# A change to a kernel

A Trainium2 kernel in raw Bass. Each change is traced through the code before it is run; then its result is given, and at the end why.

## The inputs

From the reference program:

~~~python
kernel_name = 'mk_gnn_resnorm_d1_gnn_r16_466f2a'
~~~

The reference program's inputs, by name, type and shape:

~~~text
x: float32 [3125, 128]
src: int32 [100000]
dst: int32 [100000]
edge_type_5: int32 [100000]
L0_gnn_W_Q: float32 [5, 8, 128, 16]
L0_gnn_W_K: float32 [5, 8, 128, 16]
L0_gnn_W_V: float32 [5, 8, 128, 16]
L0_gnn_attn_bias: float32 [5, 8]
L0_gnn_out_proj_w: float32 [128, 128]
L0_gnn_out_proj_b: float32 [128]
L0_gnn_ln_gamma: float32 [128]
L0_gnn_ln_beta: float32 [128]
~~~

## The kernel

This version passes the check below. Parts that the changes do not touch are left out, as marked.

~~~python
import concourse.bass as bass
from concourse import mybir
from contextlib import ExitStack
N = 3125
E = 100000
R = 5
H = 8
D = 16
C = 128
NB = 25
NQ = 196
HQ = 98
NT = 4 * NQ
KEYS = N * R
DUP_ROW = KEYS + 128
ROWS = 16128
QW = C + H
AW = C + H
NEG = -1.0e9
FAR = -1.0e30
EPS = 1e-5
SPAN = 24
SLOTS = 64
LC = H + 1
LAG = 23
KR = 27
OR = 25
PF = 3
SEEK = 250
POOL = 10304
TURNS = (3, 6, 9, 13, 16)
EARLY = (17, 18, 19, 20)
NORMS = (5, 6, 7, 13, 14)
FETCH = 2
F32 = mybir.dt.float32
BF16 = mybir.dt.bfloat16
I32 = mybir.dt.int32
U32 = mybir.dt.uint32
ALU = mybir.AluOpType
ACT = mybir.ActivationFunctionType
AX = mybir.AxisListType
def first_quad(b):
    return max(8 * b - 2, 0)
def last_quad(b):
    return min(8 * b + 9, NQ - 1)
def last_block(q):
    return min((16 * q + 58) // 128, NB - 1)
class Own:
    def __init__(self, sems, inc, per):
        self.sems = sems
        self.inc = inc
        self.per = per
    def wait(self, eng, turn):
        n = len(self.sems)
        if n == 1:
            eng.wait_ge(self.sems[0], (turn + 1) * (self.inc * self.per))
        else:
            eng.wait_ge(self.sems[turn % n], (turn // n + 1) * self.inc * self.per)
    def wait_all(self, eng, times):
        for t in range(max(times - len(self.sems), 0), times):
            self.wait(eng, t)
    def end(self, ins, i):
        sem = self.sems[0] if len(self.sems) == 1 else self.sems[i % len(self.sems)]
        for one in ins if isinstance(ins, list) else [ins]:
            one.then_inc(sem, self.inc)
class Counted:
    def __init__(self, sem, per):
        self.sem = sem
        self.per = per
        self.values = []
    def wait(self, eng, turn):
        eng.wait_ge(self.sem, self.values[turn])
    def wait_all(self, eng, times):
        self.wait(eng, times - 1)
    def end(self, ins, i):
        for one in ins if isinstance(ins, list) else [ins]:
            one.then_inc(self.sem, 1)
class Queues:
    def __init__(self, nc, ctx, parent=None):
        self.nc = nc
        self.ctx = ctx
        self.parent = parent
        self.steps = dict(parent.steps) if parent else {}
        names = ("scalar", "vector", "gpsimd", "tensor")
        self.tick = parent.tick if parent else ctx.enter_context(nc.semaphore("tick"))
        self.counts = parent.counts if parent else {k: ctx.enter_context(nc.semaphore("n_" + k)) for k in names}
        self.count = {}
        self.lists = {"sync": [], "scalar": [], "vector": [], "gpsimd": [], "tensor": []}
    def step(self, eng, name, inc, rolled):
        if name in self.steps:
            return
        inc, n, per = (*inc, 1)[:3] if isinstance(inc, tuple) else (inc, 1, 1)
        if inc == 1 and not rolled:
            self.steps[name] = Counted(self.counts[eng], per)
        else:
            self.steps[name] = Own([self.ctx.enter_context(self.nc.semaphore(f"s_{name}_{k}")) for k in range(n)],
                                   inc, per)
    def loop(self, count, body, rolled):
        for eng, name, inc, _, _ in body:
            self.step(eng, name, inc, rolled)
        for key in self.lists:
            mine = [b for b in body if b[0] == key]
            if not mine:
                continue
            if rolled:
                self.lists[key].append((None, mine, count))
            else:
                for i in range(count):
                    for _, name, inc, after, emit in mine:
                        fixed = [a if len(a) == 3 else (a[0], i + a[1]) for a in after]
                        self.lists[key].append((i, name, fixed, lambda e, i=i, emit=emit: emit(e, i)))
    def once(self, eng, name, inc, after, emit):
        self.step(eng, name, inc, False)
        self.lists[eng].append((-1, name, after, lambda e: emit(e, 0)))
    def at(self, eng, name, inc, turn, after, emit):
        self.step(eng, name, inc, False)
        self.lists[eng].append((turn, name, after, emit))
    def number(self):
        self.count = dict(self.parent.count) if self.parent else dict.fromkeys(self.lists, 0)
        for key, entries in self.lists.items():
            for turn, name, *_ in entries:
                if turn is not None and isinstance(self.steps[name], Counted):
                    one = self.steps[name]
                    self.count[key] += one.per
                    assert turn in (-1, len(one.values)), (name, turn, len(one.values))
                    one.values.append(self.count[key])
    def turn(self, eng, mine, i, key):
        for _, name, _, after, emit in mine:
            for a in after:
                if len(a) == 3:
                    self.steps[a[0]].wait_all(eng, a[2])
                elif a[1] == 0 or not isinstance(i, int) or i + a[1] >= 0:
                    self.steps[a[0]].wait(eng, i + a[1])
            if key == "gpsimd":
                eng.sem_inc(self.tick, 1)
            self.steps[name].end(emit(eng, i), i)
    def emit(self, key, eng):
        for entry in self.lists[key]:
            if entry[0] is None:
                _, mine, count = entry
                self.turn(eng, mine, 0, key)
                with eng.Fori(1, count) as i:
                    self.turn(eng, mine, i, key)
                continue
            turn, name, after, emit = entry
            for a in after:
                if len(a) == 3:
                    self.steps[a[0]].wait_all(eng, a[2])
                elif a[1] >= 0:
                    self.steps[a[0]].wait(eng, a[1])
            self.steps[name].end(emit(eng), max(turn, 0))
class Region:
    def __init__(self, ap):
        self.ap = ap
        self.off = 0
    def take(self, shape, dt=F32, parts=128):
        n = 1
        for k in shape:
            n *= k
        words = n if dt not in (BF16,) else (n + 1) // 2
        a = self.ap[0:parts, self.off:self.off + words]
        self.off += words
        if dt != F32:
            a = a.bitcast(dt)
        names = "abcde"[:len(shape)]
        if len(shape) > 1:
            a = a.rearrange(f"p ({' '.join(names)}) -> p {' '.join(names)}",
                            **{m: k for m, k in zip(names, shape)})
        return a
def build(nc, x, src, dst, typ, wqs, wk, wv, bias, wo, bo, gamma, beta, out):
    ctx = ExitStack()
    with ctx:
        def sb(name, shape, dt=F32):
            return ctx.enter_context(nc.sbuf_tensor(name, shape, dt))
        def ps(name, shape, dt=F32):
            return ctx.enter_context(nc.psum_tensor(name, shape, dt))
        KV = nc.dram_tensor("KVtab", [NB * 640, 2 * C], F32).ap()
        QT = nc.dram_tensor("Qtab", [NB * 640, QW], F32).ap()
        QF = nc.dram_tensor("Qfast", [NB * 640, 3 * C], BF16).ap()
        MX = nc.dram_tensor("MXtab", [ROWS, H], F32).ap()
        ACC = nc.dram_tensor("ACCtab", [ROWS, AW], F32).ap()
        CT = nc.dram_tensor("Ctab", [NB * 640, 48], BF16).ap()
        LB = [nc.dram_tensor(f"Ltab{b}", [(last_quad(b) - first_quad(b) + 1) * 512, LC], F32).ap() for b in range(NB)]
# ... lines 184 to 187 left out
        aggT = sb("aggT", [128, NB * 128 + 32])
        hb = sb("hb", [128, 10, C])
        keyf = sb("keyf", [128, NT])
        kvi = sb("kvi", [128, NT], U32)
        relk = sb("relk", [128, NT], BF16)
        reln = sb("reln", [128, NT], BF16)
        woT = sb("woT", [128, C])
        bb = sb("bb", [128, R, H])
        bob = sb("bob", [128, C])
        gab = sb("gab", [128, C])
# ... lines 198 to 204 left out
        strel = sb("strel", [128, NB], U32)
        n0i = sb("n0i", [1, NQ], I32)
        kbi = sb("kbi", [1, NQ], I32)
        flag = sb("flag", [1, 1], I32)
        pp = [ps(f"pp{i}", [128, 512]) for i in range(8)]
        early = Region(pool[:, :])
        xT = early.take([NB * 128])
        W = early.take([2, R, C])
# ... lines 213 to 234 left out
        stf = temp.take([NB])
        n0f = temp.take([NQ])
        t4 = temp.take([NQ, 4])
        viol = temp.take([4], F32, HQ)
        v196 = temp.take([NQ])
        lim6 = temp.take([NQ])
        v25 = temp.take([2, NB])
        tot = temp.take([8])
# ... lines 243 to 252 left out
        once("gpsimd", "pid", 1, [], lambda e, i: e.iota(
            pid[:, :], [[0, 1]], base=0, channel_multiplier=1, allow_small_or_imprecise_dtypes=True))
        once("gpsimd", "nf", 1, [], lambda e, i: e.iota(
            nf[:, :], [[128, NB]], base=0, channel_multiplier=1, allow_small_or_imprecise_dtypes=True))
# ... lines 257 to 337 left out
        def turn(name, plane, need, before):
            for c in range(2):
                for j in range(4):
                    once("tensor", name, 1, [(need, None, 1), ("id", None, 1)] + before,
                         lambda e, i, c=c, j=j: e.transpose(
                             pp[6 + c][:, j * HQ:(j + 1) * HQ], plane[:, c, j:512:4], ident[0:HQ, 0:HQ]))
        def turned(c):
            return pp[6 + c][:, 0:4 * HQ].rearrange("p (j r) -> p r j", j=4)
        def place(t, c):
            return t[:, c * 4 * HQ:(c + 1) * 4 * HQ].rearrange("p (r j) -> p r j", j=4)
        def first_nodes():
            for c in range(2):
                once("tensor", "tn0", 1, [("fd", None, 1), ("id", None, 1)], lambda e, i, c=c: e.matmul(
                    pp[7][:, c * HQ:(c + 1) * HQ], fd[:, c, 0:1].broadcast_to([HQ, 128]), ident[0:HQ, 0:HQ],
                    start=True, stop=True))
# ... lines 353 to 380 left out
        def violations():
            once("tensor", "vt", 1, [("v1", None, 1), ("v2", None, 1), ("v3r", None, 1), ("ones", None, 1),
                                     ("keyf", None, 2)],
                 lambda e, i: e.matmul(pp[7][0:1, 256:260], ones[0:HQ, :], viol[:, :], start=True, stop=True))
# ... lines 385 to 412 left out
        def lift(e, b, out_, w, r0, r1):
            return e.matmul(out_, xT[:, b * 128:(b + 1) * 128],
                            w[:, r0:r1, :].rearrange("p r c -> p (r c)"), start=True, stop=True)
        def parts(ap):
            return ap.rearrange("p (r c) -> p r c", c=C)
        at = q.at
        def turn_x(b, before):
            P = pp[4 + b % 2][:, 256:384]
            at("tensor", "xt", 1, b, [("xl", None, 2), ("id", None, 1), ("pk2", b - 4), ("xtc", b - 2)],
               lambda e: e.transpose(P, xs[:, b, :], ident[:, :]))
            return lambda: at("scalar", "xtc", 1, b, [("xt", b)] + before, lambda e: e.activation(
                xT[:, b * 128:(b + 1) * 128], P, ACT.Copy))
        def early_q(b, part):
            P = pp[6]
# ... lines 427 to 527 left out
        def _(e):
            run("sync", e)
        @block.scalar
        def _(e):
            run("scalar", e)
        @block.vector
        def _(e):
            run("vector", e)
        @block.gpsimd
        def _(e):
            run("gpsimd", e)
        @block.tensor
        def _(e):
            run("tensor", e)
def general(q, pp, v):
    once, loop = q.once, q.loop
    KV, QT, MX, ACC = v["KV"], v["QT"], v["MX"], v["ACC"]
    keyf, kvi, ident, pid, aggT = (v[k] for k in ("keyf", "kvi", "ident", "pid", "aggT"))
    room = Region(v["ring"][:, :])
    def sb(name, shape, dt=F32):
        return room.take(shape[1:], dt)
# ... lines 549 to 566 left out
    L = sb("g_L", [128, NT * H])
# ... lines 568 to 575 left out
    X = sb("g_X", [128, H, 128])
    mx = sb("g_mx", [128, H])
    ex = sb("g_ex", [128, H])
    EV = sb("g_EV", [128, AW])
    up = sb("g_up", [128, AW])
    KR, LB0, LB1, TT = pp[0][:, 0:128], pp[1], pp[2], pp[3][:, 0:AW]
    at = bass.ds
    def gather(buf, tab, idx):
        return lambda e, i: e.indirect_dma_start(buf[:, :], None, tab, bass.IndirectOffsetOnAxis(idx[:, 0:1], 0))
    def scatter(buf, tab, idx):
        return lambda e, i: e.indirect_dma_start(tab, bass.IndirectOffsetOnAxis(idx[:, 0:1], 0), buf[:, :], None)
    def row_of(col):
        return lambda e, i: e.matmul(KR, col[:, 0:1].broadcast_to([128, 128]), ident[:, :], start=True, stop=True)
    def spread(e, i):
        for h in range(H):
            last = e.matmul((LB0, LB1)[h // 4][:, (h % 4) * 128:(h % 4 + 1) * 128],
                            lg[:, h:h + 1].broadcast_to([128, 128]), ident[:, :], start=True, stop=True)
        return last
# ... lines 594 to 650 left out
    loop(NT, [
# ... lines 652 to 675 left out
        ("gpsimd", "gsa", 16, [("bup", 0), ("bwi", 0), ("bga", 0)], scatter(up, ACC, wi)),
    ], True)
    ca = sb("c_a", [128, R, AW])
    cs = sb("c_s", [128, R, H])
    cg = sb("c_g", [128, C])
    loop(NB, [
# ... lines 682 to 684 left out
        ("vector", "ceps", 1, [("cld", 0), ("cmul", -1)], lambda e, b: e.tensor_scalar(
            cs[:, :, :], ca[:, :, C:AW], 1e-12, None, ALU.add)),
        ("vector", "crec", 1, [("ceps", 0)], lambda e, b: e.reciprocal(cs[:, :, :], cs[:, :, :])),
    ] + [
        ("vector", f"cm{r}", 1, [("crec", 0)], lambda e, b, r=r: e.tensor_tensor(
            ca[:, r, 0:C].rearrange("p (h d) -> p h d", d=D), ca[:, r, 0:C].rearrange("p (h d) -> p h d", d=D),
            cs[:, r, :, None].broadcast_to([128, H, D]), ALU.mult)) for r in range(R)
    ] + [
        ("vector", "cmul", 1, [(f"cm{r}", 0) for r in range(R)] + [("ctr", -1)], lambda e, b: e.tensor_reduce(
# ... lines 694 to 699 left out
def finish(q, pp, v):
# ... lines 701 to 703 left out
    res = room.take([NB, C])
    hb = room.take([2, C])
    st = room.take([2, 6])
    mv = room.take([2, 2])
    sd = room.take([2])
    epst = room.take([1])
    q.once("vector", "feps", 1, [], lambda e, i: e.memset(epst[:, :], EPS))
    def stats(p, src, before):
        return [
            ("vector", f"{p}bs", 1, before, lambda e, b: e.bn_stats(st[:, b % 2, :], src(b))),
            ("vector", f"{p}ba", 1, [(f"{p}bs", 0)], lambda e, b: e.bn_aggr(mv[:, b % 2, :], st[:, b % 2, :])),
            ("scalar", f"{p}sq", 1, [(f"{p}ba", 0), ("feps", None, 1)], lambda e, b: e.activation(
                sd[:, b % 2:b % 2 + 1], mv[:, b % 2, 1:2], ACT.Sqrt, bias=epst[:, 0:1])),
            ("vector", f"{p}rc", 1, [(f"{p}sq", 0)], lambda e, b: e.reciprocal(
                sd[:, b % 2:b % 2 + 1], sd[:, b % 2:b % 2 + 1])),
            ("vector", f"{p}nm", 1, [(f"{p}rc", 0)], lambda e, b: e.tensor_scalar(
                src(b), src(b), mv[:, b % 2, 0:1], sd[:, b % 2:b % 2 + 1], ALU.subtract, ALU.mult)),
        ]
    h = lambda b: hb[:, b % 2, :]
    body = [
        ("tensor", "fo", 1, [("agg", None, NB), ("fh0", -1)], lambda e, b: e.matmul(
            pp[6][:, 0:128], aggT[:, b * 128:(b + 1) * 128], woT[:, :], start=True, stop=True)),
        ("vector", "fh0", 1, [("fo", 0), ("fcp", -1)], lambda e, b: e.tensor_tensor(h(b), pp[6][:, 0:128], bob[:, :], ALU.add)),
        ("vector", "fh1", 1, [("fh0", 0)], lambda e, b: e.tensor_tensor(h(b), h(b), xs[:, b, :], ALU.add)),
    ] + stats("f", h, [("fh1", 0)]) + [
        ("vector", "fg", 1, [("fnm", 0)], lambda e, b: e.tensor_tensor(h(b), h(b), gab[:, :], ALU.mult)),
        ("vector", "fb", 1, [("fg", 0)], lambda e, b: e.tensor_tensor(h(b), h(b), beb[:, :], ALU.add)),
        ("vector", "fx", 1, [("fb", 0)], lambda e, b: e.tensor_tensor(h(b), h(b), xs[:, b, :], ALU.add)),
# ... lines 732 to 738 left out
def fast(q, pp, v):
    q.ends = []
    at = q.at
    ring, xs, aggT, hb, keyf, kvi, relk, reln = (
        v[k] for k in ("ring", "xs", "aggT", "hb", "keyf", "kvi", "relk", "reln"))
    woT, bb, bob, gab, beb, identb, nk, io32, strel, n0i, kbi = (
        v[k] for k in ("woT", "bb", "bob", "gab", "beb", "identb", "nk", "io32", "strel", "n0i", "kbi"))
    wq, ident = v["wq"], v["ident"]
    negb = v["negb"]
# ... lines 748 to 752 left out
    X = room.take([2, H, SLOTS])
# ... lines 754 to 762 left out
    LR = sb("LR", [128, KR, 4, LC])
    lwin = sb("lwin", [128, SLOTS * LC])
    pen = sb("pen", [128, 2, SLOTS])
    mxs = sb("mxs", [128, R, H])
    m2 = sb("m2", [128, R, H])
    sm = sb("sm", [128, R, H])
    c16 = sb("c16", [128, R, 16])
    cres = sb("cres", [128, R, 16])
    cst = sb("cst", [128, R, 3, 16], BF16)
# ... lines 772 to 774 left out
    one = sb("one", [128, 1])
    epst = sb("epst", [128, 1])
    st = sb("st", [128, 2, 6])
    mv = sb("mv", [128, 2, 10, 2])
    sd = sb("sd", [128, 2, 10])
    at("vector", "npid", 1, 0, [("pid", None, 1)], lambda e: e.tensor_scalar(
        npid[:, :], pid[:, :], -1.0, None, ALU.mult))
    at("vector", "one", 1, 0, [], lambda e: e.memset(one[:, :], 1.0))
    at("vector", "eps", 1, 0, [], lambda e: e.memset(epst[:, :], EPS))
    at("vector", "az", 1, 0, [], lambda e: e.memset(aggT[:, :], 0.0))
    regs = {}
    def values(e, key, table, what, k):
        if k % 8 == 0 or (key, what) not in regs:
            base = k - k % 8
            n = min(8, NQ - base)
            if (key, what) not in regs:
                regs[key, what] = [e.alloc_register(f"{what}{m}") for m in range(8)]
            e.load(regs[key, what][:n], table[0:1, base:base + n])
        top = (N - 1) * (5 if table is kbi else 1)
        return e.snap(regs[key, what][k % 8], min_val=0, max_val=top)
    def gathers(k):
        def emit(e):
            return [e.indirect_dma_start(
                kv[:, k % KR, j, :], None, KV, bass.IndirectOffsetOnAxis(kvi[:, 4 * k + j:4 * k + j + 1], 0))
                for j in range(4)]
        at("gpsimd", "kv", (16, 6, 4), k, [("tabk", None, NB), ("woT", None, 1), ("av", k - KR), ("prod", k - KR), ("kv", k - 6)]
           , emit)
    def spread(k):
        def emit(e):
            for j in range(4):
                last = e.matmul(pp[0][:, j * C:(j + 1) * C],
                                relk[:, 4 * k + j:4 * k + j + 1].broadcast_to([128, 128]), identb[:, :],
                                start=True, stop=True)
            return last
        at("tensor", "bc", 1, k, [("relk", None, 1), ("idb", None, 1), ("pk0", None, NB), ("abs", k - 1)], emit)
        at("scalar", "abs", 1, k, [("bc", k), ("npid", 0), ("oh", k - 1), ("tabk", None, NB)],
           lambda e: e.activation(ab[:, :], pp[0][:, :], ACT.Abs, bias=npid[:, 0:1]))
        at("scalar", "oh", 1, k, [("abs", k), ("one", 0), ("ce", k - OR)],
           lambda e: e.activation(ohr[:, k % OR, :], ab[:, :], ACT.Relu, bias=one[:, 0:1], scale=-1.0))
    def load_q(k):
        at("sync", "qw", (16, 3), k, [("tp", None, 2), ("tq", max(last_block(k) - 2, -1)), ("kbi", None, 1), ("qe", k - 2)],
           lambda e: e.dma_start(qwin[:, k % 2, :], QF[bass.ds(values(e, "sync", kbi, "kq", k), 128), :]))
    def make_q(b, turn):
        n = b - 2
        if turn == 0:
            at("tensor", "xq", 1, n, [("pk1", None, NB), ("ql1", n - 1)],
               lambda e: e.transpose(pp[1][:, 0:C], xs[:, b, :], ident[:, :]))
            at("scalar", "xqc", 1, n, [("xq", n), ("qa1", n - 1), ("tabk", None, NB)],
               lambda e: e.activation(xqT[:, :], pp[1][:, 0:C], ACT.Copy, scale=0.25))
            return
        half, part = divmod(turn - 1, 3)
        r0, r1 = (0, 4) if half == 0 else (4, R)
        P = pp[1][:, 0:(r1 - r0) * C]
        sums, cut = (("qa", "qh"), ("qs", "qm"), ("qt", "ql"))[part]
        def emit(e):
            last = e.matmul(P, xqT[:, :], wq[:, r0:r1, :].rearrange("p r c -> p (r c)"), start=True, stop=part == 0)
            for m in range(part):
                last = e.matmul(P.rearrange("p (r c) -> p r c", c=C), negb[:, :], stq[:, r0:r1, m, :],
                                start=False, stop=m == part - 1)
            return last
        before = ("xqc", n) if turn == 1 else (("qh0", "qm0", "ql0", "qh1", "qm1")[turn - 2], n)
        at("tensor", f"{sums}{half}", 1, n, [before, ("wlq", None, 1), ("idn", None, 1)], emit)
        at("scalar", f"{cut}{half}", 1, n, [(f"{sums}{half}", n), ("tq", n - 1)], lambda e: e.activation(
            stq[:, r0:r1, part, :], P.rearrange("p (r c) -> p r c", c=C), ACT.Copy))
        if turn == 6:
            at("sync", "tq", (16, 2), n, [("ql1", n)], lambda e: e.dma_start(
                QF[b * 640:(b + 1) * 640, :].rearrange("(p r) c -> p (r c)", r=R),
                stq[:, :, :, :].rearrange("p r m c -> p (r m c)")))
    def queries(k):
        def emit(e):
            for j in range(4):
                for m in range(3):
                    last = e.matmul(pp[2 + k % 2][:, j * C:(j + 1) * C], ohr[:, k % OR, j * C:(j + 1) * C],
                                    qwin[:, k % 2, m * C:(m + 1) * C], start=(m == 0), stop=(m == 2))
            return last
        at("tensor", "qe", 1, k, [("oh", k), ("qw", k), ("prod", k - 2)], emit)
    def holders(k):
        return [b for b in range(NB) if first_quad(b) <= k <= last_quad(b)]
    written = {}
    def logits(k, part):
        used = [(f"lb{b}", None, last_quad(b) - first_quad(b) + 1) for b in holders(k - KR)] if k >= KR else []
        if part == 0:
            at("vector", "prod", 1, k, [("qe", k), ("kv", k), ("red", k - 1)], lambda e: e.tensor_tensor(
                prod[:, :].rearrange("p (j c) -> p j c", j=4), pp[2 + k % 2][:, :].rearrange("p (j c) -> p j c", j=4),
                kv[:, k % KR, :, 0:C], ALU.mult))
        elif part == 1:
            at("vector", "red", 1, k, [("prod", k), ("ta", k - KR)] + used, lambda e: e.tensor_reduce(
                LR[:, k % KR, :, 0:H], prod[:, :].rearrange("p (j h d) -> p j h d", j=4, d=D), AX.X, ALU.add))
        elif part == 2:
            at("vector", "kc", 1, k, [("keyf", None, 2)] + used, lambda e: e.tensor_copy(
                LR[:, k % KR, :, H], keyf[:, 4 * k:4 * k + 4]))
        else:
            for b in holders(k):
                t = written.get(b, 0)
                written[b] = t + 1
                f = (k - first_quad(b)) * 512
                at("sync", f"lb{b}", 16, t, [("red", k), ("kc", k)], lambda e, b=b, f=f: e.dma_start(
                    LB[b][f:f + 512, :].rearrange("(p j) c -> p (j c)", j=4),
                    LR[:, k % KR, :, :].rearrange("p j c -> p (j c)")))
    def fetch(b):
        n = last_quad(b) - first_quad(b) + 1
        at("gpsimd", "sg", (16, 2), b, [(f"lb{b}", None, n), ("xa", R * b - 1)],
           lambda e: e.indirect_dma_start(lwin[:, :], None, LB[b], bass.IndirectOffsetOnAxis(strel[:, b:b + 1], 0)))
    def maxima(t, part):
        b, r = divmod(t, R)
        win = lwin.rearrange("p (j c) -> p c j", c=LC)
        if part == 0:
            at("vector", "pen", 1, t, [("sg", b), ("xa", t - 2), ("nk", None, 1)], lambda e: e.tensor_scalar(
                pen[:, t % 2, :], win[:, H, :], nk[:, r, b:b + 1], FAR, ALU.not_equal, ALU.mult))
        elif part == 1:
            at("vector", "xa", 1, t, [("pen", t), ("ex", t - 2)], lambda e: e.tensor_tensor(
                X[:, t % 2, :, :], win[:, 0:H, :], pen[:, t % 2, None, :].broadcast_to([128, H, SLOTS]), ALU.add))
        elif part == 2:
            at("vector", "xm", 1, t, [("xa", t), ("ms", t - R)], lambda e: e.tensor_reduce(
                mxs[:, r, :], X[:, t % 2, :, :], AX.X, ALU.max))
        elif part == 3:
            at("vector", "ms", 1, t, [("xm", t), ("mt", t - R)], lambda e: e.tensor_tensor(
                m2[:, r, :], mxs[:, r, :], bb[:, r, :], ALU.add))
        elif part == 4:
            at("vector", "mt", 1, t, [("ms", t), ("ex", t - R), ("cl1", b - 1)],
               lambda e: e.scalar_tensor_tensor(
                   c16[:, r, 0:H], m2[:, r, :], NEG, bb[:, r, :], ALU.max, ALU.subtract))
        else:
            at("vector", "mu", 1, t, [("mt", t)], lambda e: e.tensor_scalar(
                c16[:, r, 0:H], c16[:, r, 0:H], -1.0, None, ALU.mult))
    def exps(t):
        b, r = divmod(t, R)
        def emit(e):
            return [e.activation(X[:, t % 2, h, :], X[:, t % 2, h, :], ACT.Exp, bias=c16[:, r, h:h + 1],
                                 accum_out=sm[:, r, h:h + 1]) for h in range(H)]
        at("scalar", "ex", (1, 1, H), t, [("mu", t), ("ra", b - 1)], emit)
    def constants(b):
        at("vector", "ra", 1, b, [("ex", R * b + R - 1)], lambda e: e.tensor_scalar(
            c16[:, :, H:16], sm[:, :, :], 1e-12, None, ALU.add))
        at("vector", "rb", 1, b, [("ra", b)], lambda e: e.reciprocal(c16[:, :, H:16], c16[:, :, H:16]))
        cs = cst[:, :, :, :]
        at("vector", "ch", 1, b, [("rb", b), ("cw", b - 1)], lambda e: e.tensor_copy(cs[:, :, 0, :], c16[:, :, :]))
        at("vector", "cl0", 1, b, [("ch", b)], lambda e: e.tensor_tensor(
            cres[:, :, :], c16[:, :, :], cs[:, :, 0, :], ALU.subtract))
        at("vector", "cm", 1, b, [("cl0", b)], lambda e: e.tensor_copy(cs[:, :, 1, :], cres[:, :, :]))
        at("vector", "cl1", 1, b, [("cm", b)], lambda e: e.tensor_tensor(
            cs[:, :, 2, :], cres[:, :, :], cs[:, :, 1, :], ALU.subtract))
        at("sync", "cw", (16, 2), b, [("cl1", b)], lambda e: e.dma_start(
            CT[b * 640:(b + 1) * 640, :].rearrange("(p r) c -> p (r c)", r=R),
            cs.rearrange("p r m c -> p (r m c)")))
    def load_c(k):
        n = last_block(k) + 1
        at("sync", "cl", (16, 3), k, [("cw", None, n), ("kbi", None, 1), ("ce", k - 3)],
           lambda e: e.dma_start(cwin[:, k % 3, :], CT[bass.ds(values(e, "sync", kbi, "kc", k), 128), :]))
    def bring(k):
        def emit(e):
            for j in range(4):
                for m in range(3):
                    last = e.matmul(pp[4 + k % 2][:, j * 16:(j + 1) * 16], ohr[:, k % OR, j * C:(j + 1) * C],
                                    cwin[:, k % 3, m * 16:(m + 1) * 16], start=(m == 0), stop=(m == 2))
            return last
        at("tensor", "ce", 1, k, [("oh", k), ("cl", k), ("atn", k - 2)], emit)
    def consts_of(k, lo):
        return pp[4 + k % 2][:, 0:64].rearrange("p (j c) -> p j c", j=4)[:, :, lo:lo + H]
    def shift(k):
        at("vector", "ta", 1, k, [("ce", k), ("te", k - 2), ("red", k)], lambda e: e.tensor_tensor(
            tt[:, k % 2, :, :], LR[:, k % KR, :, 0:H], consts_of(k, 0), ALU.add))
        at("scalar", "te", 1, k, [("ta", k), ("atn", k - 2)], lambda e: e.activation(
            te[:, k % 2, :, :], tt[:, k % 2, :, :], ACT.Exp))
    def weigh(k, part):
        if part == 0:
            at("vector", "on", 1, k, [("reln", None, 2), ("io32", None, 1), ("ag", k - 2)], lambda e: e.tensor_tensor(
                ohn[:, k % 2, :, :], reln[:, 4 * k:4 * k + 4, None].broadcast_to([128, 4, 32]),
                io32[:, None, :].broadcast_to([128, 4, 32]), ALU.is_equal))
        elif part == 1:
            at("vector", "atn", 1, k, [("te", k), ("av", k - 2)], lambda e: e.tensor_tensor(
                te[:, k % 2, :, :], te[:, k % 2, :, :], consts_of(k, H), ALU.mult))
        else:
            at("vector", "av", 1, k, [("atn", k), ("ag", k - 2)], lambda e: e.tensor_tensor(
                av[:, k % 2, :].rearrange("p (j h d) -> p j h d", j=4, d=D),
                kv[:, k % KR, :, C:2 * C].rearrange("p j (h d) -> p j h d", d=D),
                te[:, k % 2, :, :, None].broadcast_to([128, 4, H, D]), ALU.mult))
    def collect(k):
        def emit(e):
            for j in range(4):
                last = e.matmul(pp[6 + k % 2][:, 0:32], av[:, k % 2, j * C:(j + 1) * C], ohn[:, k % 2, j, :],
                                start=(j == 0), stop=(j == 3))
            return last
        at("tensor", "ag", 1, k, [("av", k), ("on", k), ("aa", k - 2)]
           + [("h0", b) for b in range(NB) if last_quad(b) + 1 == k - 2], emit)
    def gather_in(k):
        def emit(e):
            to = aggT[:, bass.ds(values(e, "vector", n0i, "na", k), 32)]
            return e.tensor_tensor(to, to, pp[6 + k % 2][:, 0:32], ALU.add)
        at("vector", "aa", 1, k, [("ag", k), ("az", 0), ("aa", k - 1), ("n0i", None, 1)], emit)
    def project(b):
        P = pp[6 + (last_quad(b) + 1) % 2][:, 128:256]
        m = b % 10
        def emit(e):
            e.matmul(P, aggT[:, b * 128:(b + 1) * 128], woT[:, :], start=True, stop=False)
            return e.matmul(P, one[0:1, 0:1].broadcast_to([1, 128]), bob[0:1, :], start=False, stop=True)
        at("tensor", "fo", 1, b, [("aa", min(last_quad(b) + 1, NQ - 1)), ("woT", None, 1), ("h0", b - 1),
                                  ("one", 0)], emit)
        at("vector", "h0", 1, b, [("fo", b)] + ([("n2", b - 10), ("od", b // 5 - 2)] if b >= 10 else []),
           lambda e: e.tensor_tensor(hb[:, m, :], P, xs[:, b, :], ALU.add))
    def project_stats(b):
        m = b % 10
        at("vector", "b1", 1, b, [("h0", b)], lambda e: e.bn_stats(st[:, 0, :], hb[:, m, :]))
        at("vector", "b2", 1, b, [("b1", b)], lambda e: e.bn_aggr(mv[:, 0, m, :], st[:, 0, :]))
    def root(g, n):
        m = g % 2 * 5
        at("scalar", f"q{n}", 1, g, [(f"b{2 * n}", 5 * g + 4), ("eps", 0)], lambda e: e.activation(
            sd[:, n - 1, m:m + 5], mv[:, n - 1, m:m + 5, 1], ACT.Sqrt, bias=epst[:, 0:1]))
    def inverse(g, n):
        m = g % 2 * 5
        at("vector", f"r{n}", 1, g, [(f"q{n}", g)], lambda e: e.reciprocal(sd[:, n - 1, m:m + 5], sd[:, n - 1, m:m + 5]))
    def norm1(b, part):
        g, m = b // 5, b % 10
        y = hb[:, m, :]
        if part == 0:
            at("vector", "n1", 1, b, [("r1", g)], lambda e: e.scalar_tensor_tensor(
                y, y, mv[:, 0, m, 0:1], gab[:, :], ALU.subtract, ALU.mult))
        elif part == 1:
            at("vector", "g1", 1, b, [("n1", b)], lambda e: e.scalar_tensor_tensor(
                y, y, sd[:, 0, m:m + 1], xs[:, b, :], ALU.mult, ALU.add))
        elif part == 2:
            at("vector", "g2", 1, b, [("g1", b)], lambda e: e.tensor_tensor(y, y, beb[:, :], ALU.add))
        elif part == 3:
            at("vector", "b3", 1, b, [("g2", b)], lambda e: e.bn_stats(st[:, 1, :], y))
        else:
            at("vector", "b4", 1, b, [("b3", b)], lambda e: e.bn_aggr(mv[:, 1, m, :], st[:, 1, :]))
    def norm2(g):
        for m in range(5):
            k = g % 2 * 5 + m
            at("vector", "n2", 1, 5 * g + m, [("r2", g)], lambda e, k=k: e.tensor_scalar(
                hb[:, k, :], hb[:, k, :], mv[:, 1, k, 0:1], sd[:, 1, k:k + 1], ALU.subtract, ALU.mult))
        k = g % 2 * 5
        if g < 4:
            at("sync", "od", 16, g, [("n2", 5 * g + 4)], lambda e: e.dma_start(
                out[640 * g:640 * (g + 1), :].rearrange("(b p) c -> p b c", p=128), hb[:, k:k + 5, :]))
        else:
            at("sync", "od", 16, 4, [("n2", 24)], lambda e: e.dma_start(
                out[2560:3072, :].rearrange("(b p) c -> p b c", p=128), hb[:, 0:4, :]))
            at("sync", "od", 16, 5, [("n2", 24)], lambda e: e.dma_start(out[3072:N, :], hb[0:53, 4, :]))
    for k in range(PF):
        gathers(k)
    load_q(0)
    load_q(1)
    spread(0)
    spread(1)
    queries(0)
    S = NQ + LAG + 22
    first, begin = {}, 0
    for t in range(R * NB):
        begin = max(begin, last_quad(t // R) + 2 + t % R)
        first[begin] = t
        begin += 2 if t % R == R - 1 else 1
    second = {s + 1: t for s, t in first.items()}
    whole = {s + 2: t // R for s, t in first.items() if t % R == R - 1}
    done = {max(last_quad(b) + LAG + 3, 8 * b + LAG + 12): b for b in range(NB)}
    last = {s: b // 5 for s, b in done.items() if b % 5 == 4}
    norms = {}
    for s, g in last.items():
        for m in range(5):
            norms[s + (NORMS if g < 4 else (4, 5, 6, 7, 8))[m]] = 5 * g + m
    after = {s + (NORMS[4] + 2 if g < 4 else 10): g for s, g in last.items()}
    for s in range(S):
        c = s - LAG
        t, u, w = first.get(s), second.get(s), norms.get(s)
        if s + PF < NQ:
            gathers(s + PF)
        for b in range(NB):
            if min(last_quad(b) + FETCH, NQ - 1) == s + PF:
                fetch(b)
        if s + 2 < NQ:
            load_q(s + 2)
        if 0 <= c + 1 < NQ:
            load_c(c + 1)
        if 0 <= c < NQ:
            bring(c)
            shift(c)
        if s + 2 < NQ:
            spread(s + 2)
        if s + 1 < NQ:
            queries(s + 1)
        if 0 <= c - 1 < NQ:
            collect(c - 1)
        if s % 8 < 7 and s // 8 + 2 < NB:
            make_q(s // 8 + 2, s % 8)
        if u is not None:
            for part in (3, 4, 5):
                maxima(u, part)
            exps(u)
        if s - 3 in last:
            inverse(last[s - 3], 1)
        if s - 1 in after:
            inverse(after[s - 1], 2)
            norm2(after[s - 1])
        if s < NQ:
            logits(s, 0)
        if w is not None:
            norm1(w, 0)
        if 0 <= c < NQ:
            weigh(c, 0)
        if s < NQ:
            logits(s, 1)
        if w is not None:
            norm1(w, 1)
        if 0 <= c < NQ:
            weigh(c, 1)
        if s < NQ:
            logits(s, 2)
            logits(s, 3)
        if w is not None:
            norm1(w, 2)
        if t is not None:
            maxima(t, 0)
        if 0 <= c < NQ:
            weigh(c, 2)
        if w is not None:
            norm1(w, 3)
        if t is not None:
            maxima(t, 1)
        if 0 <= c - 1 < NQ:
            gather_in(c - 1)
        if w is not None:
            norm1(w, 4)
        if t is not None:
            maxima(t, 2)
        if s in done:
            project(done[s])
        if s - 1 in done:
            project_stats(done[s - 1])
        if s in whole:
            constants(whole[s])
        if s in after:
            root(after[s], 2)
        if s - 2 in last:
            root(last[s - 2], 1)
    q.ends = [(f"lb{b}", last_quad(b) - first_quad(b) + 1) for b in range(NB)] + [("cw", NB), ("tq", NB - 2), ("tp", 2), ("od", 6)]
_INS = ["x", "src", "dst", "edge_type_5", "L0_gnn_W_Q", "L0_gnn_W_K", "L0_gnn_W_V", "L0_gnn_attn_bias",
        "L0_gnn_out_proj_w", "L0_gnn_out_proj_b", "L0_gnn_ln_gamma", "L0_gnn_ln_beta"]
def kernel(**inputs):
    import numpy as np
    import concourse.bacc as bacc
    from concourse.bass_utils import run_bass_kernel_spmd
    nc = bacc.Bacc("TRN2", target_bir_lowering=False, num_devices=1)
    arrays, args = {}, []
    for name in _INS:
        a = np.ascontiguousarray(inputs[name])
        arrays["in_" + name] = a
        args.append(nc.dram_tensor("in_" + name, a.shape, mybir.dt.from_np(a.dtype), kind="ExternalInput").ap())
    args.append(nc.dram_tensor("out_0", (N, C), F32, kind="ExternalOutput").ap())
    build(nc, *args)
    r = run_bass_kernel_spmd(nc, [arrays], core_ids=[0])
    return r.results[0]["out_0"]
~~~

## The check

Each version is built for the chip and then run in the instruction-level simulator with its race detector on. The run must end, and the outputs must be finite and agree with the reference within bounds. A version can fail by a data race, a semaphore race, a deadlock, NaN or inf, wrong values, a read of memory that it has not written, or a refusal by the build. The simulator fills memory that was never written with NaN and refuses most reads of bytes that still belong to an earlier tile.

## Change 1, to the kernel above

~~~diff
--- before.py
+++ after.py
@@ -30,8 +30,10 @@
 POOL = 10304
 TURNS = (3, 6, 9, 13, 16)
 EARLY = (17, 18, 19, 20)
-NORMS = (5, 6, 7, 13, 14)
+NORMS = (3, 4, 5, 11, 12)
 FETCH = 2
+CATCH = 140
+DOUBLE = (1, 2, 3)
 F32 = mybir.dt.float32
 BF16 = mybir.dt.bfloat16
 I32 = mybir.dt.int32
@@ -890,19 +892,16 @@
         elif part == 3:
             at("vector", "ms", 1, t, [("xm", t), ("mt", t - R)], lambda e: e.tensor_tensor(
                 m2[:, r, :], mxs[:, r, :], bb[:, r, :], ALU.add))
-        elif part == 4:
+        else:
             at("vector", "mt", 1, t, [("ms", t), ("ex", t - R), ("cl1", b - 1)],
                lambda e: e.scalar_tensor_tensor(
-                   c16[:, r, 0:H], m2[:, r, :], NEG, bb[:, r, :], ALU.max, ALU.subtract))
-        else:
-            at("vector", "mu", 1, t, [("mt", t)], lambda e: e.tensor_scalar(
-                c16[:, r, 0:H], c16[:, r, 0:H], -1.0, None, ALU.mult))
+                   c16[:, r, 0:H], m2[:, r, :], NEG, bb[:, r, :], ALU.max, ALU.subtract, reverse1=True))
     def exps(t):
         b, r = divmod(t, R)
         def emit(e):
             return [e.activation(X[:, t % 2, h, :], X[:, t % 2, h, :], ACT.Exp, bias=c16[:, r, h:h + 1],
                                  accum_out=sm[:, r, h:h + 1]) for h in range(H)]
-        at("scalar", "ex", (1, 1, H), t, [("mu", t), ("ra", b - 1)], emit)
+        at("scalar", "ex", (1, 1, H), t, [("mt", t), ("ra", b - 1)], emit)
     def constants(b):
         at("vector", "ra", 1, b, [("ex", R * b + R - 1)], lambda e: e.tensor_scalar(
             c16[:, :, H:16], sm[:, :, :], 1e-12, None, ALU.add))
@@ -962,6 +961,10 @@
             to = aggT[:, bass.ds(values(e, "vector", n0i, "na", k), 32)]
             return e.tensor_tensor(to, to, pp[6 + k % 2][:, 0:32], ALU.add)
         at("vector", "aa", 1, k, [("ag", k), ("az", 0), ("aa", k - 1), ("n0i", None, 1)], emit)
+    groups = (range(0, 5), range(5, 10), range(10, 15), range(15, 20), range(20, 23), range(23, NB))
+    group = {b: g for g, members in enumerate(groups) for b in members}
+    def span(g):
+        return groups[g][0] % 10, groups[g][-1] % 10 + 1
     def project(b):
         P = pp[6 + (last_quad(b) + 1) % 2][:, 128:256]
         m = b % 10
@@ -970,21 +973,21 @@
             return e.matmul(P, one[0:1, 0:1].broadcast_to([1, 128]), bob[0:1, :], start=False, stop=True)
         at("tensor", "fo", 1, b, [("aa", min(last_quad(b) + 1, NQ - 1)), ("woT", None, 1), ("h0", b - 1),
                                   ("one", 0)], emit)
-        at("vector", "h0", 1, b, [("fo", b)] + ([("n2", b - 10), ("od", b // 5 - 2)] if b >= 10 else []),
+        at("vector", "h0", 1, b, [("fo", b)] + ([("n2", b - 10), ("od", group[b - 10])] if b >= 10 else []),
            lambda e: e.tensor_tensor(hb[:, m, :], P, xs[:, b, :], ALU.add))
     def project_stats(b):
         m = b % 10
         at("vector", "b1", 1, b, [("h0", b)], lambda e: e.bn_stats(st[:, 0, :], hb[:, m, :]))
         at("vector", "b2", 1, b, [("b1", b)], lambda e: e.bn_aggr(mv[:, 0, m, :], st[:, 0, :]))
     def root(g, n):
-        m = g % 2 * 5
-        at("scalar", f"q{n}", 1, g, [(f"b{2 * n}", 5 * g + 4), ("eps", 0)], lambda e: e.activation(
-            sd[:, n - 1, m:m + 5], mv[:, n - 1, m:m + 5, 1], ACT.Sqrt, bias=epst[:, 0:1]))
+        lo, hi = span(g)
+        at("scalar", f"q{n}", 1, g, [(f"b{2 * n}", groups[g][-1]), ("eps", 0)], lambda e: e.activation(
+            sd[:, n - 1, lo:hi], mv[:, n - 1, lo:hi, 1], ACT.Sqrt, bias=epst[:, 0:1]))
     def inverse(g, n):
-        m = g % 2 * 5
-        at("vector", f"r{n}", 1, g, [(f"q{n}", g)], lambda e: e.reciprocal(sd[:, n - 1, m:m + 5], sd[:, n - 1, m:m + 5]))
+        lo, hi = span(g)
+        at("vector", f"r{n}", 1, g, [(f"q{n}", g)], lambda e: e.reciprocal(sd[:, n - 1, lo:hi], sd[:, n - 1, lo:hi]))
     def norm1(b, part):
-        g, m = b // 5, b % 10
+        g, m = group[b], b % 10
         y = hb[:, m, :]
         if part == 0:
             at("vector", "n1", 1, b, [("r1", g)], lambda e: e.scalar_tensor_tensor(
@@ -998,19 +1001,19 @@
             at("vector", "b3", 1, b, [("g2", b)], lambda e: e.bn_stats(st[:, 1, :], y))
         else:
             at("vector", "b4", 1, b, [("b3", b)], lambda e: e.bn_aggr(mv[:, 1, m, :], st[:, 1, :]))
-    def norm2(g):
-        for m in range(5):
-            k = g % 2 * 5 + m
-            at("vector", "n2", 1, 5 * g + m, [("r2", g)], lambda e, k=k: e.tensor_scalar(
-                hb[:, k, :], hb[:, k, :], mv[:, 1, k, 0:1], sd[:, 1, k:k + 1], ALU.subtract, ALU.mult))
-        k = g % 2 * 5
-        if g < 4:
-            at("sync", "od", 16, g, [("n2", 5 * g + 4)], lambda e: e.dma_start(
-                out[640 * g:640 * (g + 1), :].rearrange("(b p) c -> p b c", p=128), hb[:, k:k + 5, :]))
+    def norm2(b):
+        m = b % 10
+        at("vector", "n2", 1, b, [("r2", group[b])], lambda e: e.tensor_scalar(
+            hb[:, m, :], hb[:, m, :], mv[:, 1, m, 0:1], sd[:, 1, m:m + 1], ALU.subtract, ALU.mult))
+    def store(g):
+        lo, hi = span(g)
+        b0 = groups[g][0] * 128
+        if g < 5:
+            at("sync", "od", 16, g, [("n2", groups[g][-1])], lambda e: e.dma_start(
+                out[b0:b0 + (hi - lo) * 128, :].rearrange("(b p) c -> p b c", p=128), hb[:, lo:hi, :]))
         else:
-            at("sync", "od", 16, 4, [("n2", 24)], lambda e: e.dma_start(
-                out[2560:3072, :].rearrange("(b p) c -> p b c", p=128), hb[:, 0:4, :]))
-            at("sync", "od", 16, 5, [("n2", 24)], lambda e: e.dma_start(out[3072:N, :], hb[0:53, 4, :]))
+            at("sync", "od", 16, 5, [("n2", 24)], lambda e: e.dma_start(out[b0:3072, :], hb[:, lo, :]))
+            at("sync", "od", 16, 6, [("n2", 24)], lambda e: e.dma_start(out[3072:N, :], hb[0:53, lo + 1, :]))
     for k in range(PF):
         gathers(k)
     load_q(0)
@@ -1018,7 +1021,6 @@
     spread(0)
     spread(1)
     queries(0)
-    S = NQ + LAG + 22
     first, begin = {}, 0
     for t in range(R * NB):
         begin = max(begin, last_quad(t // R) + 2 + t % R)
@@ -1026,16 +1028,64 @@
         begin += 2 if t % R == R - 1 else 1
     second = {s + 1: t for s, t in first.items()}
     whole = {s + 2: t // R for s, t in first.items() if t % R == R - 1}
-    done = {max(last_quad(b) + LAG + 3, 8 * b + LAG + 12): b for b in range(NB)}
-    last = {s: b // 5 for s, b in done.items() if b % 5 == 4}
-    norms = {}
-    for s, g in last.items():
-        for m in range(5):
-            norms[s + (NORMS if g < 4 else (4, 5, 6, 7, 8))[m]] = 5 * g + m
-    after = {s + (NORMS[4] + 2 if g < 4 else 10): g for s, g in last.items()}
-    for s in range(S):
-        c = s - LAG
-        t, u, w = first.get(s), second.get(s), norms.get(s)
+    known = {b: s for s, b in whole.items()}
+    END = last_quad(NB - 1) + 3
+    sums, c, s = [], 0, 0
+    while c <= END:
+        mine = []
+        for n in range(2 if s >= CATCH and (s % 8 in DOUBLE or s >= NQ) else 1):
+            if s >= LAG and c <= END and (c + 1 >= NQ or known[last_block(c + 1)] < s):
+                mine.append(c)
+                c += 1
+        sums.append(mine)
+        s += 1
+    done, shown = {}, {}
+    for s, mine in enumerate(sums):
+        for c in mine:
+            for b in range(NB):
+                if c == last_quad(b) + 3:
+                    done[c] = b
+                    shown.setdefault(s + 1, []).append(b)
+    todo, queue = {}, []
+    for s in sorted(shown):
+        for b in shown[s]:
+            if b == groups[group[b]][-1]:
+                queue.append((s, group[b]))
+    free = 0
+    for s, g in queue:
+        n = len(groups[g])
+        start = max(s + 1, free)
+        late = g >= 4
+        at_ = [start + 2 + m for m in range(n)] if late else [start + 1 + m for m in NORMS]
+        todo.setdefault(start, []).append(lambda g=g: root(g, 1))
+        todo.setdefault(start + 1, []).append(lambda g=g: inverse(g, 1))
+        for m, k in enumerate(at_):
+            todo.setdefault(k, []).append(("norm", groups[g][m]))
+        k = at_[-1] + 1
+        todo.setdefault(k, []).append(lambda g=g: root(g, 2))
+        todo.setdefault(k + 1, []).append(lambda g=g: inverse(g, 2))
+        for m, b in enumerate(groups[g]):
+            k2 = k + 1 + (0 if late else m)
+            todo.setdefault(k2, []).append(lambda b=b: norm2(b))
+        todo.setdefault(k2, []).append(lambda g=g: store(g))
+        free = k2 + 1
+    def sum_front(c):
+        if c + 1 < NQ:
+            load_c(c + 1)
+        if c < NQ:
+            bring(c)
+            shift(c)
+    def sum_end(c):
+        if 0 <= c - 1 < NQ:
+            gather_in(c - 1)
+        if c in done:
+            project(done[c])
+    for s in range(max([len(sums), *todo, *whole]) + 1):
+        mine = sums[s] if s < len(sums) else []
+        c = mine[0] if mine else NQ + 9
+        t, u = first.get(s), second.get(s)
+        jobs = todo.get(s, [])
+        w = [j[1] for j in jobs if isinstance(j, tuple)]
         if s + PF < NQ:
             gathers(s + PF)
         for b in range(NB):
@@ -1043,11 +1093,7 @@
                 fetch(b)
         if s + 2 < NQ:
             load_q(s + 2)
-        if 0 <= c + 1 < NQ:
-            load_c(c + 1)
-        if 0 <= c < NQ:
-            bring(c)
-            shift(c)
+        sum_front(c)
         if s + 2 < NQ:
             spread(s + 2)
         if s + 1 < NQ:
@@ -1057,56 +1103,55 @@
         if s % 8 < 7 and s // 8 + 2 < NB:
             make_q(s // 8 + 2, s % 8)
         if u is not None:
-            for part in (3, 4, 5):
+            for part in (3, 4):
                 maxima(u, part)
             exps(u)
-        if s - 3 in last:
-            inverse(last[s - 3], 1)
-        if s - 1 in after:
-            inverse(after[s - 1], 2)
-            norm2(after[s - 1])
         if s < NQ:
             logits(s, 0)
-        if w is not None:
-            norm1(w, 0)
-        if 0 <= c < NQ:
+        for b in w:
+            norm1(b, 0)
+        if c < NQ:
             weigh(c, 0)
         if s < NQ:
             logits(s, 1)
-        if w is not None:
-            norm1(w, 1)
-        if 0 <= c < NQ:
+        for b in w:
+            norm1(b, 1)
+        if c < NQ:
             weigh(c, 1)
         if s < NQ:
             logits(s, 2)
             logits(s, 3)
-        if w is not None:
-            norm1(w, 2)
+        for b in w:
+            norm1(b, 2)
         if t is not None:
             maxima(t, 0)
-        if 0 <= c < NQ:
+        if c < NQ:
             weigh(c, 2)
-        if w is not None:
-            norm1(w, 3)
+        for b in w:
+            norm1(b, 3)
         if t is not None:
             maxima(t, 1)
-        if 0 <= c - 1 < NQ:
-            gather_in(c - 1)
-        if w is not None:
-            norm1(w, 4)
+        sum_end(c)
+        for b in w:
+            norm1(b, 4)
         if t is not None:
             maxima(t, 2)
-        if s in done:
-            project(done[s])
-        if s - 1 in done:
-            project_stats(done[s - 1])
+        for c in mine[1:]:
+            sum_front(c)
+            if 0 <= c - 1 < NQ:
+                collect(c - 1)
+            if c < NQ:
+                for part in (0, 1, 2):
+                    weigh(c, part)
+            sum_end(c)
+        for b in shown.get(s, []):
+            project_stats(b)
         if s in whole:
             constants(whole[s])
-        if s in after:
-            root(after[s], 2)
-        if s - 2 in last:
-            root(last[s - 2], 1)
-    q.ends = [(f"lb{b}", last_quad(b) - first_quad(b) + 1) for b in range(NB)] + [("cw", NB), ("tq", NB - 2), ("tp", 2), ("od", 6)]
+        for j in jobs:
+            if not isinstance(j, tuple):
+                j()
+    q.ends = [(f"lb{b}", last_quad(b) - first_quad(b) + 1) for b in range(NB)] + [("cw", NB), ("tq", NB - 2), ("tp", 2), ("od", 7)]
 _INS = ["x", "src", "dst", "edge_type_5", "L0_gnn_W_Q", "L0_gnn_W_K", "L0_gnn_W_V", "L0_gnn_attn_bias",
         "L0_gnn_out_proj_w", "L0_gnn_out_proj_b", "L0_gnn_ln_gamma", "L0_gnn_ln_beta"]
 def kernel(**inputs):
~~~

### Trace

1. The hunks, in order.
- Constants: `NORMS` becomes (3, 4, 5, 11, 12); new `CATCH = 140`, `DOUBLE = (1, 2, 3)`.
- `maxima`: step `mu` is removed; `mt` gains `reverse1=True`; touches `c16[:, r, 0:H]`.
- `exps`: `ex` waits on `mt` in place of `mu`.
- New `groups` (5, 5, 5, 5, 3, 2 blocks), `group`, `span`.
- `project`: `h0` waits on `("od", group[b - 10])`.
- `root`, `inverse`: slices of `sd`, `mv` by `span`; `norm1`: `g` is `group[b]` in place of `b // 5`.
- `norm2` per block; new `store(g)`: seven `od` DMAs from `hb` to `out`.
- Schedule: `sums`, `done`, `shown`, `todo` replace the fixed lag; a second quad per step from 140; `q.ends` has `("od", 7)`.
- `early_q`, `finish` and `run` are partly left out.

2. `mt`. The old pair computed -(max(m2, NEG) - bb); a reversed second operation gives bb - max(m2, NEG), the same value. The Trainium skill does not say whether this instruction takes such a flag; the builder is not printed, so the point stays open. `mu` carried only `("mt", t)`, and `ex` now holds that wait. `ra` waits on `ex`, so readers of `c16` stay ordered after `mt`.

3. Pace of `sums`. `first` for block b starts at 8b+11, so `known[b]` = 8b+17 up to b = 23 (201). For b = 24, `last_quad` = 195, starts are 200 to 204, `known[24]` = 206. `last_block(c+1)` >= b when c >= 8b-4, so such c needs s >= 8b+18. With c = s-23, c = 8b-4 comes at s = 8b+19: one step of slack. Up to s = 144, c = s-23 (121 at 144). s = 145: c = 122, 123. s = 146: known[16] = 145 < 146, so 124, 125. s = 147: 126, 127. s = 148 to 151: 128 to 131. s = 152, 153: c = 132 needs known[17] = 153 < s, so both are empty. The pattern repeats: s = 8b+18 takes 8b-4, 8b-3; s = 8b+19 takes 8b-2, 8b-1; then one a step, then two idle steps.

4. Idle steps. `c = NQ + 9` = 205: `load_c`, `bring`, `collect`, `weigh`, `gather_in` are all guarded out, and 205 is not in `done` (largest key 198). Nothing is emitted.

5. The end. b = 23: s = 202 takes 180, 181; with s >= NQ doubling, 203 to 205 take 182 to 187. c = 188 needs known[24] = 206 < s: s = 207 takes 188, 189; 208 to 211 take 190 to 197; 212 takes 198. `done` keys are 8b+12 for b <= 23 (196 for b = 23) and 198 for b = 24: no two blocks share a key.

6. Can `load_c` wait on a `cw` queued behind it on sync? The gate puts `constants(last_block(c+1))` in an earlier step, so `cw` is ahead. `load_c(0)`: the old loop issued it at c = -1, since `0 <= c + 1`. In the new loop `sums` starts at c = 0, and `sum_front(0)` calls `load_c(1)`. No call ever passes k = 0: the prologue has `gathers`, `load_q`, `spread`, `queries` only, and idle steps use 205.

7. Follow the missing `load_c(0)`. `cl` has inc `(16, 3)`: an `Own` with three semaphores, `end` increments `sems[k % 3]`, and `wait(turn)` needs `sems[turn % 3] >= (turn // 3 + 1) * 16`. Without k = 0, `sems[0]` is raised by k = 3, 6, ..., 195. At s = 23, `sum_front(0)` runs `load_c(1)` then `bring(0)`; the name `cl` exists, so the lookup works. `ce` turn 0 waits `("cl", 0)`: `sems[0] >= 16`. The first increment of `sems[0]` comes from `load_c(3)`, emitted in `sum_front(2)`, which waits `("ce", k - 3)` = `("ce", 0)`; `a[1] >= 0` holds, so the wait is emitted. `ce` 0 on tensor waits for `cl` 3, and `cl` 3 on sync waits for `ce` 0. That is a cycle on every schedule.

8. Does anything fail before it? The build comes first. `Counted` steps assert turn order. `ce`, `ta`, `te`, `on`, `atn`, `av` follow c = 0, 1, ... in order; `ag`, `aa` follow c-1; `fo`, `h0`, `b1`, `b2` follow b. `q1`, `r1`, `q2`, `r2` follow g, as `start = max(s + 1, free)` serialises groups; `n1` and `n2` rise with b. Within one step of `todo`, `inverse(g, 2)` is appended before `norm2`. All waited turns of the `Counted` steps exist: `("r1", g)` has six values, `("n2", b-10)` is below 25. `at_` does not shadow `at`. The lambdas bind g and b by default, and `root`, `store` compute `lo, hi` locally. `max([len(sums), *todo, *whole])` takes integers.

9. Shapes of `store`. g = 4: span (0, 3), `b0` = 2560, rows 2560 to 2944, source `hb[:, 0:3, :]`. g = 5: span (3, 5), `b0` = 2944, rows 2944 to 3072 from `hb[:, 3, :]`, rows 3072 to 3125 from `hb[0:53, 4, :]`. All match, and seven DMAs meet `("od", 7)`.

10. Steps 0 to 22 before the cycle. These hold gathers, queries, logits, maxima and constants as before, with only the `mt` edit of step 2; `sums` is empty there. At s = 23 tensor blocks on `ce` 0 before any read of `cwin`, so slot 0 is never read unwritten. Vector blocks at `ta` 0, scalar at `te` 0. Sync goes on to `load_c(1)`, which waits on `("cw", None, 1)` and completes into `sems[1]`, then stops at an `lb` DMA for s = 23 waiting on `red` 23, which is queued on vector behind `ta` 0. GpSimd stops when its waits on `av` or `xa` come. No new race arises in this stretch.

11. Remaining places, briefly. The `od` step has one semaphore. `h0` for b = 20 waits `("od", 2)` = 48; group 3's store could count toward it only if issued earlier, and it waits on `n2` 19; the earlier waits for 16 and 32 precede it on vector, but a possible mix of increments lies far past s = 23. `project` for b = 23 (c = 196) and b = 24 (c = 198) both use `pp[6][:, 128:256]`, ordered by `("h0", b - 1)`. For b = 23, `ag` 195 uses `pp[7]`, and `fo` waits `("aa", 194)`, which frees `pp[6]`. `("ce", k - OR)` in `spread(s + 2)` is `ce` s-23, emitted no later than before, since c never falls behind s-23: at s = 153, c-1 = 131 >= 130.

12. Weighing. The dropped `load_c(0)` makes a certain cycle between `ce` turn 0 on tensor and `cl` turn 3 on sync, reached at step 23, ahead of every later concern. A refusal of `reverse1` would come earlier, but no printed line supports it. The forecast is a deadlock.

Verdict before the run: it deadlocks (chance of passing: 2 in 100).

### Result

The version deadlocked.

~~~text
DeadlockException: Deadlock detected!
simulate(): machine quiescent with 30 timeline(s) still parked — deadlock:
  core 0 I-13073: parked on SemWait { wait: SyncWait { sync_type: semaphore, id: 104, ant_name: Some("n_tensor"), wait_mode: sem_ge_imm, wait_value: Some(208), wait_reg: None }, receive_overhead_ns: 11 }
  core 0 I-23564: parked on SemWait { wait: SyncWait { sync_type: semaphore, id: 102, ant_name: Some("n_vector"), wait_mode: sem_ge_imm, wait_value: Some(239), wait_reg: None }, receive_overhead_ns: 8 }
  core 0 I-28295: parked on SemWait { wait: SyncWait { sync_type: semaphore, id: 184, ant_name: Some("s_cl_0"), wait_mode: sem_ge_imm, wait_value: Some(16), wait_reg: None }, receive_overhead_ns: 29 }
  core 0 I-6833: parked on SemWait { wait: SyncWait { sync_type: semaphore, id: 102, ant_name: Some("n_vector"), wait_mode: sem_ge_imm, wait_value: Some(230), wait_reg: None }, receive_overhead_ns: 8 }
  core 0 I-6837: parked on DeviceAcq
~~~

## Trying a fix

Step 7 found this fault. `s_cl_0` parked at 16 is `ce` turn 0 waiting for `cl` turn 0, which no call emits; five of 30 timelines are printed. The repair must issue `load_c(0)` after `cw` 0 on sync, so `sum_front(0)` suits, and the prologue would not.

~~~diff
--- before.py
+++ after.py
@@ -1071,4 +1071,6 @@
         free = k2 + 1
     def sum_front(c):
+        if c == 0:
+            load_c(0)
         if c + 1 < NQ:
             load_c(c + 1)
~~~

`load_c(0)` now precedes `load_c(1)` on sync at step 23, after `constants(0)` at step 17, so `s_cl_0` reaches 16 and `ce` 0 can start; the modulo counts of `cl` hold again. The risk lies in what the deadlock hid: doubled steps from 140, the single `od` semaphore and the value given by `reverse1=True`. Recounting shows h0 10, 15 and 20 waiting for `od` 0, 1 and 2 before the next stores, so a pass is likely. Chance of passing: 87 in 100.

The patched version passed the check.

The run confirms that the missing load was the only fault that the check finds, and the patched version was not run on a chip. This is a cure: `load_c(0)` both raises `s_cl_0` and fills `cwin[:, 0, :]`. It gives up one step of lead, since the load once stood at step 22, ahead of `bring(0)` at 23. The run tested the doubled steps and `reverse1=True` only together.

## Why change 1 failed

The rule is in `Own.wait`: turn 0 of a step needs its own increment, and later turns on the same semaphore cannot stand in for it when they wait on its consumer. The passing kernel issued this load at c = -1, through `if 0 <= c + 1 < NQ: load_c(c + 1)`.

A chip would hang too (not run), since the wait cannot be met on any schedule; the Trainium skill, "Debugging Trainium Hangs", lists unsatisfiable semaphore waits as a cause.

The trace in hindsight. Steps 6 and 7 decided it, by the right cause.

Step 3: "starts are 200 to 204, `known[24]` = 206" is false; `begin` is 199 + 2, so starts are 201 to 205 and `known[24]` = 207. Step 5 inherits this: "s = 207 takes 188, 189" should be s = 208, 190 to 197 fall at 209 to 212, not 208 to 211, and 198 falls at 213, not 212. Step 3's "The pattern repeats" also fails for b = 22: the `s >= NQ` clause makes s = 196 and 197 take 176 to 179, two each, and 198 to 201 are then empty. Step 1's "a second quad per step from 140" is loose, and the same goes for "doubled steps from 140" in the try: the code asks for `s % 8 in DOUBLE` or `s >= NQ`, so the first doubled step is 145. Step 10: "as before, with only the `mt` edit" is false; step 22 also lost `load_c(0)`.

Step 2 rested on the unprinted builder. The build accepted `reverse1`, and the patched version keeps it with correct values. The single `od` semaphore of step 11 also stands there. By the code the store of group 3 waits on `n2` 19, which vector runs at step 207, after the wait of `h0` 20 at step 194, so its increment is ordered after that wait.

To carry over. When a lagged loop with a one-ahead prefetch (`load_c(c + 1)` under `0 <= c + 1`) is rewritten so that its index starts at 0, list the turns still emitted and check that turn 0 has a producer for the semaphore its consumer waits on.
